# Dilated local attention with gating, then channel attention, with group norms

A Trainium2 kernel in raw Bass, and a series of changes to it. Each change is traced through the code, then its result is given.

The kernel runs five engine streams in one block and orders them by counted semaphores. Two phases of four batches are group-normalised and projected to q, k and v through banks of `ps`. `multiply_qk`, `sum_scores`, a softmax and `spread` then form a 3x3 attention at dilations 1, 2, 4 and 8, whose products `multiply_pv` writes and GpSimd and VectorE add up. Twelve chunks per phase pass from `spread` to `multiply_pv` through `ps`, alternating between banks 0-1 and banks 2-3 under `spread_ready` and `pv_ready`. `restore` puts the sums back into channel order for a first residual, after which four groups of two batches go through a second norm, a channel attention and a second residual. `keep_clock` issues filler matmuls that keep the tensor engine busy.

## The inputs

The reference program's inputs, by name, type and shape:

~~~text
x: float32 [8, 128, 16, 16]
L0_conv_w_qkv: float32 [384, 128]
L0_conv_w_gate: float32 [4, 128]
L0_conv_b_gate: float32 [4]
L1_conv_W_qkv: float32 [128, 128]
L1_conv_b_qkv: float32 [128]
L1_conv_W_proj: float32 [128, 128]
L1_conv_b_proj: float32 [128]
~~~

## The kernel

This version passes the check below.

~~~python
from contextlib import ExitStack
import concourse.bass as bass
from concourse import mybir
P = 128
B, H, W = 8, 16, 16
N = H * W
DIL = (1, 2, 4, 8)
ND = len(DIL)
CD = P // ND
HEADS = 2
HD = CD // HEADS
KK = 9
PHASES = 2
SLOTS = B // PHASES
QP = N // 4
QR = H // 4
GC = 4
H1 = 4
HD1 = P // H1
PAD = [d if d < 4 else 0 for d in DIL]
ROWS = [H + 2 * p for p in PAD]
EPS = 1e-5
SCALE0 = float(HD) ** -0.5
SCALE1 = float(N) ** -0.5
CENTRE_FIRST = (1, 0, 2)
GB = 2
GROUPS = B // GB
NORM_ON_ACT = (4, 6, 1, 3, 5, 7)
NORM_ON_DVE = (2, 3)
POOL_SUMS = (ND, 2)
RSQRT_AFTER = ((1, 0, 4), (1, 1, 0))
F32 = mybir.dt.float32
ALU = mybir.AluOpType
ACT = mybir.ActivationFunctionType
AX = mybir.AxisListType
W_QKV, W_GATE, W_1T, W_PT, W_B1, W_BP, W_BG, W_END = 0, 384, 388, 516, 644, 645, 646, 650
C_ID, C_GRP, C_RED, C_BLK, C_DIL, C_END = 0, 128, 256, 384, 512, 516
def columns(d, ci):
    co = (ci - 1) * d
    return max(0, -co), min(W, W - co), co
def pieces(s):
    d = DIL[s]
    if PAD[s]:
        return [(3, 0, 1, 0, 0, 0, d, H)]
    return [(1, 1, 0, 0, 0, 0, 0, H), (2, 0, 2, d, -d, 0, d, H - d)]
def row_offsets(s, j):
    if PAD[s]:
        return 0, 3
    return (0 if QR * j >= DIL[s] else 1), (3 if QR * j + DIL[s] < H else 2)
def additions(s):
    pairs = [(3 * ci + 1, 3 * ci + ri) for ci, ri in ((1, 0), (0, 0), (1, 2), (0, 2), (2, 0))]
    pairs += [(4, 1), (7, 8), (4, 7)]
    after = [None, None, 0, 1, None, 3, 4, 6]
    return [(t, a, f) for (t, a), f in zip(pairs, after)]
ADDS = len(additions(0))
ADD_NEEDS = (1, 2, 2, 2, 3, 3, 3, 3)
def valid_rows(s, ri):
    if PAD[s]:
        return 0, H
    ro = (ri - 1) * DIL[s]
    return max(0, -ro), min(H, H - ro)
def view(t, offset, dims, p0=0, parts=P):
    step = t[:].ap[0][0]
    return bass.AP(t, p0 * step + offset, [[step, parts]] + [list(x) for x in dims if x[1] > 1])
def build(nc, x, wpack, consts, selc, out):
    with ExitStack() as ctx:
        def sb(name, shape, dtype=F32):
            return ctx.enter_context(nc.sbuf_tensor(name, shape, dtype))
        def sem(name):
            return ctx.enter_context(nc.semaphore(name))
        xt = sb("xt", [P, B, N])
        xn = sb("xn", [P, B, N])
        wp = sb("wp", [P, W_END])
        cs = sb("cs", [P, C_END])
        sel = sb("sel", [P, 2, ND, P])
        q = sb("q", [P, ND, PHASES, N])
        k = [sb(f"k{s}", [P, PHASES, ROWS[s], W]) for s in range(ND)]
        v = [sb(f"v{s}", [P, PHASES, ROWS[s], W]) for s in range(ND)]
        qk = [sb(f"qk{s}", [P, KK, N]) for s in range(ND)]
        pv = [sb(f"pv{s}", [P, KK, N]) for s in range(ND)]
        acc = sb("acc", [P, PHASES, ND, N])
        shifted = sb("shifted", [P, KK, QP])
        expd = sb("expd", [P, KK, QP])
        prob = sb("prob", [P, PHASES, KK, QP])
        smax = sb("smax", [P, QP])
        ssum = sb("ssum", [P, QP])
        srec = sb("srec", [P, QP])
        sums = sb("sums", [P, B, 2])
        sums1 = sb("sums1", [P, B, 2])
        gst = sb("gst", [P, B, 2])
        gsq = sb("gsq", [P, B])
        gvar = sb("gvar", [P, B])
        mhalf = sb("mhalf", [P, B])
        rstd = sb("rstd", [P, B])
        nbias = sb("nbias", [P, B])
        warm = sb("warm", [P, 1])
        pooled = sb("pooled", [P, B])
        pexp = sb("pexp", [P, PHASES, P])
        glog = sb("glog", [P, PHASES, ND])
        gsh = sb("gsh", [P, PHASES, ND])
        gex = sb("gex", [P, PHASES, ND])
        gpick = sb("gpick", [P, PHASES, ND])
        gmax = sb("gmax", [P, PHASES])
        minus = sb("minus", [P, 1])
        per_n = sb("per_n", [P, 1])
        signs = sb("signs", [P, 2])
        gtwo = sb("gtwo", [P, PHASES, ND // 2])
        gsum = sb("gsum", [P, PHASES])
        grec = sb("grec", [P, PHASES])
        gsel = sb("gsel", [P, PHASES])
        gate = sb("gate", [P, PHASES])
        x1 = sb("x1", [P, B, N])
        xn1 = sb("xn1", [P, GROUPS, GB, N])
        pT = sb("pT", [P, GROUPS, GB * 2, P])
        amax = sb("amax", [P, GROUPS, GB])
        ash = sb("ash", [P, GROUPS, GB, HD1])
        aex = sb("aex", [P, GROUPS, GB, HD1])
        asum = sb("asum", [P, GROUPS, GB])
        arec = sb("arec", [P, GROUPS, GB])
        ablk = sb("ablk", [P, GROUPS, GB, P])
        mT = sb("mT", [P, GROUPS, GB, P])
        p1 = sb("p1", [P, GROUPS, GB, N])
        ps = ctx.enter_context(nc.psum_tensor("ps", [P, 8, 512], F32))
        SC = (4, 6)
        ST = 7
        PROJ_BANKS = (0, 1, 2, 3, 6)
        IDLE_BANK = 5
        BANK = (4, 6, 0, 2)
        Q_IN_PSUM = [(0, s, PHASES - 1) for s in range(2, ND)]
        def q_columns(s):
            return 512 * SC[0] + N * (s % 2)
        x_loaded = [sem(f"x_loaded{i}") for i in range(4)]
        w_loaded = sem("w_loaded")
        c_loaded = sem("c_loaded")
        grp_loaded = sem("grp_loaded")
        sel_zeroed = sem("sel_zeroed")
        sel_loaded = sem("sel_loaded")
        halo_zeroed = sem("halo_zeroed")
        dve_settled = sem("dve_settled")
        cells_set = sem("cells_set")
        sum_ready = sem("sum_ready")
        square_ready = sem("square_ready")
        gstats_ready = sem("gstats_ready")
        nbias_ready = sem("nbias_ready")
        var_ready = sem("var_ready")
        rstd_ready = sem("rstd_ready")
        pool_settled = sem("pool_settled")
        xn_ready = sem("xn_ready")
        xn_act_ready = sem("xn_act_ready")
        pexp_ready = sem("pexp_ready")
        glog_ready = sem("glog_ready")
        gate_ready = sem("gate_ready")
        gshift_ready = sem("gshift_ready")
        gexp_ready = sem("gexp_ready")
        proj_ready = sem("proj_ready")
        proj_copied = sem("proj_copied")
        q_ready = sem("q_ready")
        qk_ready = sem("qk_ready")
        scores_ready = sem("scores_ready")
        shift_ready = sem("shift_ready")
        exp_ready = sem("exp_ready")
        prob_ready = sem("prob_ready")
        spread_ready = sem("spread_ready")
        pv_ready = sem("pv_ready")
        added = sem("added")
        dve_added = sem("dve_added")
        restored = sem("restored")
        xn1_act_ready = sem("xn1_act_ready")
        xn1_ready = sem("xn1_ready")
        pT_ready = sem("pT_ready")
        pT_copied = sem("pT_copied")
        att_ready = sem("att_ready")
        ashift_ready = sem("ashift_ready")
        aexp_ready = sem("aexp_ready")
        ablk_ready = sem("ablk_ready")
        mT_ready = sem("mT_ready")
        mT_copied = sem("mT_copied")
        p1_ready = sem("p1_ready")
        p1_copied = sem("p1_copied")
        fin_ready = sem("fin_ready")
        out_ready = sem("out_ready")
        out_stored = sem("out_stored")
        ident = cs[:, C_ID:C_ID + P]
        def group(g):
            first = PHASES * GB * (g % 2) + g // 2
            return slice(first, first + PHASES * (GB - 1) + 1, PHASES)
        def batch(g, i):
            return group(g).start + PHASES * i
        tiles = []
        for ph in range(PHASES):
            tiles += [(kind, s, ph) for s in range(ND) for kind in (0, 1) if (kind, s, ph) not in Q_IN_PSUM]
            tiles += [(2, s, ph) for s in range(ND)]
        def of_phase(ph):
            return slice(ph, B, PHASES)
        def operands(ph, s, n, target, slot):
            ci, ri = divmod(slot, 3)
            c0, c1, _ = columns(DIL[s], ci)
            r0, r1 = valid_rows(s, ri)
            def rect(t):
                return t.rearrange("p (r c) -> p r c", c=W)[:, r0:r1, c0:c1]
            o = rect(acc[:, ph, s, :] if target == 4 else pv[s][:, target, :])
            a = rect(pv[s][:, 4, :]) if n == 0 and PAD[s] else o
            return o, a, rect(pv[s][:, slot, :])
        block = ctx.enter_context(nc.Block())
        @block.sync
        def _(sp):
            xv = x.rearrange("b c n -> c b n")
            for i in range(4):
                first = B // 2 * (i % 2) + i // 2
                bs = slice(first, first + PHASES + 1, PHASES)
                sp.dma_start(xt[:, bs, :], xv[:, bs, :]).then_inc(x_loaded[i], 16)
            sp.dma_start(wp[:], wpack).then_inc(w_loaded, 16)
            sp.wait_ge(sel_zeroed, 1)
            for j in range(4):
                sp.dma_start(sel[32 * j:32 * j + 32, j % 2, :, :], selc).then_inc(sel_loaded, 16)
            for n in range(B):
                b = batch(n // GB, n % GB)
                sp.wait_ge(out_ready, n + 1)
                sp.dma_start(out[b], x1[:, b, :]).then_inc(out_stored, 16)
            sp.wait_ge(out_stored, 16 * B)
        @block.gpsimd
        def _(pool):
            for cell, value in ((mhalf, -0.5), (minus, -1.0), (per_n, 1.0 / N)):
                nc.gpsimd.memset(cell[:], value).then_inc(cells_set, 1)
            nc.gpsimd.memset(sel[:], 0.0).then_inc(sel_zeroed, 1)
            for s in range(ND):
                if PAD[s]:
                    for t in (k[s], v[s]):
                        for r in (0, PAD[s] + H):
                            last = nc.gpsimd.memset(t[:, :, r:r + PAD[s], :], 0.0)
            last.then_inc(halo_zeroed, 1)
            pool_done = [0]
            def link(ins):
                pool_done[0] += 1
                ins.then_inc(pool_settled, 1)
                pool.wait_ge(pool_settled, pool_done[0])
            pool.wait_ge(cells_set, 3)
            def rsqrt(n, bs):
                pool.wait_ge(var_ready, n + 1)
                nc.gpsimd.tensor_tensor(rstd[:, bs], gvar[:, bs], mhalf[:, bs], ALU.pow).then_inc(rstd_ready, 1)
            for ph in range(PHASES):
                rsqrt(ph, of_phase(ph))
            pool.wait_ge(nbias_ready, PHASES)
            link(nc.gpsimd.tensor_tensor(pooled[:], sums[:, :, 0], view(per_n, 0, [[0, B]]), ALU.mult))
            link(nc.gpsimd.tensor_tensor(pooled[:], pooled[:], rstd[:], ALU.mult))
            link(nc.gpsimd.tensor_tensor(pooled[:], pooled[:], nbias[:], ALU.add))
            for ph in range(PHASES):
                dst = pexp[:, ph, :].rearrange("p (i j h) -> p i j h", j=SLOTS, h=HEADS)
                nc.gpsimd.tensor_copy(dst, view(pooled, ph, [[0, P // (SLOTS * HEADS)], [PHASES, SLOTS], [0, HEADS]])
                                      ).then_inc(pexp_ready, 1)
            pool.wait_ge(gexp_ready, 1)
            pool.wait_ge(c_loaded, 32)
            nc.gpsimd.tensor_tensor(gpick[:], gex[:], view(cs, C_DIL, [[0, PHASES], [1, ND]]), ALU.mult)
            link(nc.gpsimd.tensor_tensor(gtwo[:], gex[:, :, 0:2], gex[:, :, 2:4], ALU.add))
            link(nc.gpsimd.tensor_tensor(gsum[:], gtwo[:, :, 0], gtwo[:, :, 1], ALU.add))
            link(nc.gpsimd.tensor_tensor(grec[:], gsum[:], view(minus, 0, [[0, PHASES]]), ALU.pow))
            link(nc.gpsimd.tensor_tensor(gpick[:, :, 0:2], gpick[:, :, 0:2], gpick[:, :, 2:4], ALU.add))
            link(nc.gpsimd.tensor_tensor(gsel[:], gpick[:, :, 0], gpick[:, :, 1], ALU.add))
            nc.gpsimd.tensor_tensor(gate[:], gsel[:], grec[:], ALU.mult).then_inc(gate_ready, 1)
            base = 0
            for ph in range(PHASES):
                for s in range(POOL_SUMS[ph]):
                    for n, (target, slot, after) in enumerate(additions(s)):
                        chunk = 12 * ph + 3 * s + ADD_NEEDS[n]
                        if n == 0 or ADD_NEEDS[n] > ADD_NEEDS[n - 1]:
                            pool.wait_ge(pv_ready, chunk)
                        if after is not None:
                            pool.wait_ge(added, base + after + 1)
                        o, a, b = operands(ph, s, n, target, slot)
                        nc.gpsimd.tensor_tensor(o, a, b, ALU.add).then_inc(added, 1)
                        if (ph, s, n) in RSQRT_AFTER:
                            g = RSQRT_AFTER.index((ph, s, n))
                            rsqrt(PHASES + g, group(g))
                    base += ADDS
            for g in range(len(RSQRT_AFTER), GROUPS):
                rsqrt(PHASES + g, group(g))
        @block.scalar
        def _(act):
            act.dma_start(cs[:, C_GRP:C_GRP + P], consts[:, C_GRP:C_GRP + P]).then_inc(grp_loaded, 16)
            act.wait_ge(cells_set, 1)
            nc.scalar.activation(warm[:], mhalf[:, 0:1], ACT.Exp)
            def square_sum(n):
                ph, j = divmod(n, SLOTS)
                b = PHASES * j + ph
                act.wait_ge(x_loaded[n // 2], 16)
                nc.scalar.activation(xn1[:, b // GB, b % GB, :], xt[:, b, :], ACT.Square,
                                     accum_out=sums[:, b, 1:2]).then_inc(square_ready, 1)
            def load_consts():
                act.dma_start(cs[:, C_ID:C_ID + P], consts[:, C_ID:C_ID + P]).then_inc(c_loaded, 16)
                act.dma_start(cs[:, C_RED:C_END], consts[:, C_RED:C_END]).then_inc(c_loaded, 16)
            def first_norm(b):
                act.wait_ge(nbias_ready, b % PHASES + 1)
                nc.scalar.activation(xn[:, b, :], xt[:, b, :], ACT.Identity, bias=nbias[:, b:b + 1],
                                     scale=rstd[:, b:b + 1]).then_inc(xn_act_ready, 1)
            def copy_tile(n):
                kind, s, ph = tiles[n]
                if n == 0:
                    act.wait_ge(halo_zeroed, 1)
                act.wait_ge(proj_ready, n + 1)
                src = ps[:, PROJ_BANKS[n % len(PROJ_BANKS)], 0:N]
                if kind == 0:
                    nc.scalar.copy(q[:, s, ph, :], src).then_inc(proj_copied, 1)
                else:
                    dst = (k, v)[kind - 1][s][:, ph, PAD[s]:PAD[s] + H, :]
                    nc.scalar.copy(dst, src.rearrange("p (r c) -> p r c", c=W)).then_inc(proj_copied, 1)
            def gate_exp():
                act.wait_ge(gshift_ready, 1)
                nc.scalar.activation(gex[:], gsh[:], ACT.Exp).then_inc(gexp_ready, 1)
            def softmax_exp(ph):
                act.wait_ge(shift_ready, ph + 1)
                if ph:
                    act.wait_ge(prob_ready, ph)
                nc.scalar.activation(expd[:], shifted[:], ACT.Exp, scale=SCALE0).then_inc(exp_ready, 1)
            def squares(g):
                for i in range(GB):
                    b = batch(g, i)
                    act.wait_ge(sum_ready, B + GB * g + i + 1)
                    nc.scalar.activation(pT[:, g, 2 * i:2 * i + 2, :].rearrange("p t n -> p (t n)"), x1[:, b, :],
                                         ACT.Square, accum_out=sums1[:, b, 1:2]).then_inc(square_ready, 1)
            def norm(g, i):
                act.wait_ge(nbias_ready, PHASES + g + 1)
                b = batch(g, i)
                nc.scalar.activation(xn1[:, g, i, :], x1[:, b, :], ACT.Identity, bias=nbias[:, b:b + 1],
                                     scale=rstd[:, b:b + 1]).then_inc(xn1_act_ready, 1)
            def copy_projection(g, i):
                act.wait_ge(p1_ready, GB * g + i + 1)
                nc.scalar.activation(p1[:, g, i, :], ps[:, BANK[g] + i, 0:N], ACT.Identity,
                                     bias=wp[:, W_B1:W_B1 + 1]).then_inc(p1_copied, 1)
            def copy_pT(g, i):
                act.wait_ge(pT_ready, GB * g + i + 1)
                nc.scalar.copy(pT[:, g, 2 * i:2 * i + 2, :].rearrange("p a n -> p (a n)"),
                               ps[:, BANK[g] + i, 0:N]).then_inc(pT_copied, 1)
            def attention_exp(g):
                act.wait_ge(ashift_ready, g + 1)
                nc.scalar.activation(aex[:, g], ash[:, g], ACT.Exp, scale=SCALE1).then_inc(aexp_ready, 1)
            def copy_fused(g, i):
                act.wait_ge(mT_ready, GB * g + i + 1)
                nc.scalar.copy(mT[:, g, i, :], ps[:, BANK[g] + i, 0:P]).then_inc(mT_copied, 1)
            for n in range(8):
                square_sum(n)
            first_norm(4)
            first_norm(6)
            for n in range(4):
                copy_tile(n)
            first_norm(1)
            first_norm(3)
            copy_tile(4)
            load_consts()
            copy_tile(5)
            copy_tile(6)
            first_norm(5)
            first_norm(7)
            for n in range(7, 11):
                copy_tile(n)
            gate_exp()
            for n in range(11, 18):
                copy_tile(n)
            softmax_exp(0)
            for n in range(18, len(tiles)):
                copy_tile(n)
            softmax_exp(1)
            squares(0)
            squares(1)
            for i in range(2):
                norm(0, i)
            for i in range(2):
                norm(1, i)
            for i in range(2):
                copy_projection(0, i)
            copy_projection(1, 0)
            for i in range(2):
                copy_pT(0, i)
            copy_projection(1, 1)
            for i in range(2):
                copy_pT(1, i)
            attention_exp(0)
            squares(2)
            attention_exp(1)
            copy_fused(0, 0)
            squares(3)
            copy_fused(0, 1)
            copy_fused(1, 0)
            for i in range(2):
                copy_projection(2, i)
            copy_fused(1, 1)
            for i in range(2):
                copy_pT(2, i)
            for i in range(2):
                copy_projection(3, i)
            attention_exp(2)
            for i in range(2):
                copy_pT(3, i)
            copy_fused(2, 0)
            attention_exp(3)
            copy_fused(2, 1)
            for i in range(2):
                copy_fused(3, i)
        @block.vector
        def _(dve):
            settled = [0]
            def link(ins):
                settled[0] += 1
                ins.then_inc(dve_settled, 1)
                dve.wait_ge(dve_settled, settled[0])
            link(nc.vector.memset(signs[:, 0:1], -1.0))
            link(nc.vector.memset(signs[:, 1:2], 1.0))
            t = qk[0][:].rearrange("p (a i) (r c) -> p a (i r) c", i=3, c=W)
            nc.vector.memset(t[:, 0, :, 0:DIL[0]], 0.0)
            link(nc.vector.memset(t[:, 2, :, W - DIL[0]:W], 0.0))
            def norm_variance(n, bs, bank):
                dve.wait_ge(gstats_ready, n + 1)
                count = len(range(B)[bs])
                link(nc.vector.tensor_tensor(gst[:, bs, :], ps[:, bank, 0:2 * count].rearrange("p (b t) -> p b t", t=2),
                                             view(signs, 0, [[0, count], [1, 2]]), ALU.mult))
                link(nc.vector.tensor_tensor(gsq[:, bs], gst[:, bs, 0], gst[:, bs, 0], ALU.mult))
                nc.vector.scalar_tensor_tensor(out=gvar[:, bs], in0=gst[:, bs, 1], scalar=EPS, in1=gsq[:, bs],
                                               op0=ALU.add, op1=ALU.subtract).then_inc(var_ready, 1)
            def norm_bias(n, bs):
                dve.wait_ge(rstd_ready, n + 1)
                nc.vector.tensor_tensor(nbias[:, bs], gst[:, bs, 0], rstd[:, bs], ALU.mult).then_inc(nbias_ready, 1)
            def first_variance(ph):
                norm_variance(ph, of_phase(ph), ST)
            def first_norm_bias(ph):
                norm_bias(ph, of_phase(ph))
            def second_variance(g):
                norm_variance(PHASES + g, group(g), BANK[g])
            def second_norm_bias(g):
                norm_bias(PHASES + g, group(g))
            def channel_sum(n):
                ph, j = divmod(n, SLOTS)
                b = PHASES * j + ph
                dve.wait_ge(x_loaded[n // 2], 16)
                nc.vector.tensor_reduce(sums[:, b, 0:1], xt[:, b, :], AX.X, ALU.add).then_inc(sum_ready, 1)
            def first_norm(b):
                dve.wait_ge(nbias_ready, b % PHASES + 1)
                nc.vector.tensor_scalar(xn[:, b, :], xt[:, b, :], rstd[:, b:b + 1], nbias[:, b:b + 1],
                                        ALU.mult, ALU.add).then_inc(xn_ready, 1)
            def gate_shift():
                dve.wait_ge(glog_ready, 1)
                link(nc.vector.tensor_tensor(glog[:], ps[:, ST, 32:32 + PHASES * ND].rearrange("p (h s) -> p h s", s=ND),
                                             view(wp, W_BG, [[0, PHASES], [1, ND]]), ALU.add))
                link(nc.vector.tensor_reduce(gmax[:], glog[:], AX.X, ALU.max))
                nc.vector.tensor_tensor(gsh[:], glog[:], view(gmax, 0, [[1, PHASES], [0, ND]]),
                                        ALU.subtract).then_inc(gshift_ready, 1)
            def multiply_qk(ph, s, ci):
                if ci == 0:
                    dve.wait_ge(proj_copied, tiles.index((1, s, ph)) + 1)
                if ph and ci == 0:
                    dve.wait_ge(scores_ready, s + 1)
                in_psum = (0, s, ph) in Q_IN_PSUM
                if in_psum and ci == 0:
                    dve.wait_ge(q_ready, len(Q_IN_PSUM))
                c0, c1, co = columns(DIL[s], ci)
                for n, ri, dri, r0, dr, a0, da, rows in pieces(s):
                    o = view(qk[s], (3 * ci + ri) * N + r0 * W + c0, [[dri * N + dr * W, n], [W, rows], [1, c1 - c0]])
                    a = view(ps if in_psum else q, (q_columns(s) if in_psum else (s * PHASES + ph) * N) + r0 * W + c0,
                             [[dr * W, n], [W, rows], [1, c1 - c0]])
                    b = view(k[s], (ph * ROWS[s] + a0) * W + c0 + co, [[da * W, n], [W, rows], [1, c1 - c0]])
                    last = nc.vector.tensor_tensor(o, a, b, ALU.mult)
                if ci == 2:
                    last.then_inc(qk_ready, 1)
            def softmax_shift(ph):
                dve.wait_ge(scores_ready, ND * (ph + 1))
                link(nc.vector.tensor_reduce(smax[:], view(ps, 512 * SC[ph], [[1, QP], [256, 3], [QP, 3]]), AX.XY, ALU.max))
                if ph:
                    dve.wait_ge(exp_ready, ph)
                nc.vector.tensor_tensor(shifted[:].rearrange("p (c r) n -> p c r n", r=3),
                                        view(ps, 512 * SC[ph], [[256, 3], [QP, 3], [1, QP]]),
                                        view(smax, 0, [[0, 3], [0, 3], [1, QP]]), ALU.subtract).then_inc(shift_ready, 1)
            def softmax_divide(ph):
                dve.wait_ge(exp_ready, ph + 1)
                link(nc.vector.tensor_reduce(ssum[:], view(expd, 0, [[1, QP], [QP, KK]]), AX.X, ALU.add))
                link(nc.vector.reciprocal(srec[:], ssum[:]))
                dve.wait_ge(gate_ready, 1)
                nc.vector.scalar_tensor_tensor(out=prob[:, ph, :, :], in0=expd[:], scalar=gate[:, ph:ph + 1],
                                               in1=view(srec, 0, [[0, KK], [1, QP]]), op0=ALU.mult, op1=ALU.mult
                                               ).then_inc(prob_ready, 1)
            def multiply_pv(ph, s, chunk):
                ci = CENTRE_FIRST[chunk]
                c = 12 * ph + 3 * s + chunk
                if chunk == 0:
                    dve.wait_ge(proj_copied, tiles.index((2, s, ph)) + 1)
                dve.wait_ge(spread_ready, c + 1)
                if ph and chunk == 0:
                    dve.wait_ge(added, ADDS * (s + 1))
                c0, c1, co = columns(DIL[s], ci)
                nc_ = c1 - c0
                for n, ri, dri, r0, dr, a0, da, rows in pieces(s):
                    o = view(pv[s], (3 * ci + ri) * N + r0 * W + c0, [[dri * N + dr * W, n], [W, rows], [1, nc_]])
                    if ci == 1 and n == 1:
                        o = view(acc, (ph * ND + s) * N, [[W, rows], [1, nc_]])
                    a = view(ps, 1024 * (c % 2) + 64 * r0 + W * ri + c0, [[W * dri + 64 * dr, n], [64, rows], [1, nc_]])
                    b = view(v[s], (ph * ROWS[s] + a0) * W + c0 + co, [[da * W, n], [W, rows], [1, nc_]])
                    last = nc.vector.tensor_tensor(o, a, b, ALU.mult)
                last.then_inc(pv_ready, 1)
            def add_neighbours(ph, s):
                done = ADDS * (s - POOL_SUMS[ph])
                for n, (target, slot, after) in enumerate(additions(s)):
                    if n == 0 or ADD_NEEDS[n] > ADD_NEEDS[n - 1]:
                        dve.wait_ge(pv_ready, 12 * ph + 3 * s + ADD_NEEDS[n])
                    if after is not None:
                        dve.wait_ge(dve_added, done + after + 1)
                    o, a, b = operands(ph, s, n, target, slot)
                    nc.vector.tensor_tensor(o, a, b, ALU.add).then_inc(dve_added, 1)
            def first_residual(g):
                for i in range(GB):
                    dve.wait_ge(restored, GB * g + i + 1)
                    b = batch(g, i)
                    nc.vector.scalar_tensor_tensor(out=x1[:, b, :], in0=ps[:, BANK[g] + i, 0:N], scalar=1.0,
                                                   in1=xt[:, b, :], op0=ALU.mult, op1=ALU.add,
                                                   accum_out=sums1[:, b, 0:1]).then_inc(sum_ready, 1)
            def attention_shift(g):
                dve.wait_ge(att_ready, g + 1)
                att = ps[:, BANK[g]:BANK[g] + GB, 0:HD1]
                link(nc.vector.tensor_reduce(amax[:, g], att, AX.X, ALU.max))
                nc.vector.tensor_tensor(ash[:, g], att, view(amax, GB * g, [[1, GB], [0, HD1]]),
                                        ALU.subtract).then_inc(ashift_ready, 1)
            def attention_divide(g):
                dve.wait_ge(aexp_ready, g + 1)
                link(nc.vector.tensor_reduce(asum[:, g], aex[:, g], AX.X, ALU.add))
                link(nc.vector.reciprocal(arec[:, g], asum[:, g]))
                for i in range(GB):
                    nc.vector.scalar_tensor_tensor(out=ablk[:, g, i, :].rearrange("p (h e) -> p h e", h=H1),
                                                   in0=view(aex, (GB * g + i) * HD1, [[0, H1], [1, HD1]]),
                                                   scalar=arec[:, g, i:i + 1], in1=view(cs, C_BLK, [[HD1, H1], [1, HD1]]),
                                                   op0=ALU.mult, op1=ALU.mult).then_inc(ablk_ready, 1)
            def second_residual(g, i):
                dve.wait_ge(fin_ready, GB * g + i + 1)
                b = batch(g, i)
                nc.vector.scalar_tensor_tensor(out=x1[:, b, :], in0=ps[:, BANK[g] + i, 0:N],
                                               scalar=wp[:, W_BP:W_BP + 1], in1=x1[:, b, :], op0=ALU.add,
                                               op1=ALU.add).then_inc(out_ready, 1)
            def norm(g, i):
                b = batch(g, i)
                dve.wait_ge(nbias_ready, PHASES + g + 1)
                nc.vector.tensor_scalar(xn1[:, g, i, :], x1[:, b, :], rstd[:, b:b + 1], nbias[:, b:b + 1],
                                        ALU.mult, ALU.add).then_inc(xn1_ready, 1)
            for n in range(5):
                channel_sum(n)
            first_variance(0)
            for n in range(5, 8):
                channel_sum(n)
            first_norm_bias(0)
            first_norm(0)
            first_norm(2)
            first_variance(1)
            first_norm_bias(1)
            for i in range(3):
                multiply_qk(0, 0, i)
            for i in range(3):
                multiply_qk(0, 1, i)
            for i in range(2):
                multiply_qk(0, 2, i)
            gate_shift()
            multiply_qk(0, 2, 2)
            for i in range(3):
                multiply_qk(0, 3, i)
            for i in range(2):
                multiply_qk(1, 0, i)
            softmax_shift(0)
            multiply_qk(1, 0, 2)
            multiply_qk(1, 1, 0)
            softmax_divide(0)
            for i in range(1, 3):
                multiply_qk(1, 1, i)
            multiply_qk(1, 2, 0)
            for i in range(3):
                multiply_pv(0, 0, i)
            for i in range(1, 3):
                multiply_qk(1, 2, i)
            for i in range(2):
                multiply_pv(0, 1, i)
            for i in range(3):
                multiply_qk(1, 3, i)
            multiply_pv(0, 1, 2)
            for i in range(3):
                multiply_pv(0, 2, i)
            softmax_shift(1)
            for i in range(2):
                multiply_pv(0, 3, i)
            softmax_divide(1)
            multiply_pv(0, 3, 2)
            for i in range(3):
                multiply_pv(1, 0, i)
            multiply_pv(1, 1, 0)
            first_residual(0)
            multiply_pv(1, 1, 1)
            second_variance(0)
            first_residual(1)
            multiply_pv(1, 1, 2)
            second_variance(1)
            for i in range(2):
                multiply_pv(1, 2, i)
            second_norm_bias(0)
            second_norm_bias(1)
            multiply_pv(1, 2, 2)
            multiply_pv(1, 3, 0)
            add_neighbours(1, 2)
            for i in range(1, 3):
                multiply_pv(1, 3, i)
            add_neighbours(1, 3)
            attention_shift(0)
            attention_shift(1)
            first_residual(2)
            attention_divide(0)
            first_residual(3)
            second_variance(2)
            attention_divide(1)
            second_norm_bias(2)
            second_variance(3)
            for i in range(2):
                norm(2, i)
            second_norm_bias(3)
            for i in range(2):
                norm(3, i)
            for i in range(2):
                second_residual(0, i)
            attention_shift(2)
            attention_divide(2)
            attention_shift(3)
            second_residual(1, 0)
            attention_divide(3)
            second_residual(1, 1)
            for i in range(2):
                second_residual(2, i)
            for i in range(2):
                second_residual(3, i)
        @block.tensor
        def _(pe):
            def mm(o, w, m, start=True, stop=True):
                return nc.tensor.matmul(o, w, m, start=start, stop=stop)
            def keep_clock(n, bank=IDLE_BANK):
                for _ in range(n):
                    mm(ps[:, bank, 0:P], xt[:, 0, 0:P], xt[:, 0, 0:P])
            def first_stats(ph):
                if ph == 0:
                    pe.wait_ge(grp_loaded, 16)
                else:
                    pe.wait_ge(var_ready, ph)
                pe.wait_ge(sum_ready, SLOTS * (ph + 1))
                pe.wait_ge(square_ready, SLOTS * (ph + 1))
                mm(ps[:, ST, 0:2 * SLOTS].rearrange("p (j t) -> p j t", t=2), cs[:, C_GRP:C_GRP + P],
                   sums[:, of_phase(ph), :]).then_inc(gstats_ready, 1)
            def project(n):
                kind, s, ph = tiles[n]
                if n == 0:
                    pe.wait_ge(w_loaded, 16)
                bank = PROJ_BANKS[n % len(PROJ_BANKS)]
                if n >= len(PROJ_BANKS):
                    pe.wait_ge(proj_copied, n - len(PROJ_BANKS) + 1)
                w0 = W_QKV + P * kind + CD * s
                for j in range(SLOTS):
                    b = PHASES * j + ph
                    if n % (3 * ND) == 0:
                        every = [PHASES * i + h for h in range(PHASES) for i in range(SLOTS)]
                        same = [x for x in every if (x in NORM_ON_ACT) == (b in NORM_ON_ACT)]
                        pe.wait_ge(xn_act_ready if b in NORM_ON_ACT else xn_ready, same.index(b) + 1)
                    last = mm(ps[32 * j:32 * j + 32, bank, 0:N], wp[:, w0:w0 + CD], xn[:, b, :])
                last.then_inc(proj_ready, 1)
            def project_query(s):
                pe.wait_ge(shift_ready, 1)
                for j in range(SLOTS):
                    last = mm(view(ps, q_columns(s), [[1, N]], 32 * j, 32), wp[:, W_QKV + CD * s:W_QKV + CD * s + CD],
                              xn[:, PHASES * j + PHASES - 1, :])
                last.then_inc(q_ready, 1)
            def gate_logits():
                pe.wait_ge(pexp_ready, PHASES)
                pe.wait_ge(var_ready, PHASES)
                for ph in range(PHASES):
                    last = mm(ps[:, ST, 32 + ND * ph:32 + ND * ph + ND], pexp[:, ph, :], wp[:, W_GATE:W_GATE + ND])
                last.then_inc(glog_ready, 1)
            def sum_scores(ph, s):
                if s == 0 and ph:
                    pe.wait_ge(proj_copied, len(tiles))
                    pe.wait_ge(gshift_ready, 1)
                if s == 0 and ph == 0:
                    pe.wait_ge(c_loaded, 32)
                pe.wait_ge(qk_ready, ND * ph + s + 1)
                w = cs[:, C_RED + 32 * s:C_RED + 32 * s + 32]
                for ci, n in ((0, 2), (2, 1)) if s == 0 else ((0, 1), (1, 1), (2, 1)):
                    c0, c1, _ = columns(DIL[s], ci) if s else (0, W, 0)
                    for j in range(4):
                        i0, i1 = row_offsets(s, j)
                        def dims(offset, slot):
                            if s == 0:
                                return [[offset, n], [slot, 3], [1, QP]]
                            return [[slot, i1 - i0], [W, QR], [1, c1 - c0]]
                        o = view(ps, 512 * SC[ph] + 256 * ci + QP * i0 + c0, dims(256, QP), 32 * j, 32)
                        m = view(qk[s], (3 * ci + i0) * N + QP * j + c0, dims(3 * N, N))
                        last = mm(o, w, m, start=(s == 0), stop=(s == ND - 1 and ci > 0))
                last.then_inc(scores_ready, 1)
            def spread(ph, s, chunk):
                ci = CENTRE_FIRST[chunk]
                c = 12 * ph + 3 * s + chunk
                if c % 12 == 0:
                    pe.wait_ge(prob_ready, ph + 1)
                if c == 0:
                    pe.wait_ge(sel_loaded, 64)
                    pe.wait_ge(proj_copied, len(tiles))
                if c >= 2:
                    pe.wait_ge(pv_ready, c - 1)
                c0, c1, _ = columns(DIL[s], ci)
                for j in (0, 2, 1, 3):
                    i0, i1 = row_offsets(s, j)
                    dims = lambda slot, row: [[slot, i1 - i0], [row, QR], [1, c1 - c0]]
                    o = view(ps, 1024 * (c % 2) + 64 * QR * j + W * i0 + c0, dims(W, 64))
                    half = 64 * (j // 2)
                    m = view(prob, (ph * KK + 3 * ci + i0) * QP + c0, dims(QP, W), half, 64)
                    last = mm(o, sel[half:half + 64, j % 2, s, :], m)
                last.then_inc(spread_ready, 1)
            def restore(g):
                ph, first = g // 2, GB * (g % 2)
                if g % 2 == 0:
                    pe.wait_ge(added, ADDS * sum(POOL_SUMS[:ph + 1]))
                    if POOL_SUMS[ph] < ND:
                        pe.wait_ge(dve_added, ADDS * (ND - POOL_SUMS[ph]))
                if ph == 0:
                    pe.wait_ge(shift_ready, g + 1)
                    pe.wait_ge(qk_ready, ND * PHASES)
                if g == 2:
                    pe.wait_ge(pv_ready, 12 * PHASES)
                for i in range(GB):
                    for s in range(ND):
                        last = mm(ps[32 * s:32 * s + 32, BANK[g] + i, 0:N],
                                  ident[:, 32 * (first + i):32 * (first + i) + 32], acc[:, ph, s, :])
                    last.then_inc(restored, 1)
            def group_stats(g):
                pe.wait_ge(sum_ready, B + GB * (g + 1))
                pe.wait_ge(square_ready, B + GB * (g + 1))
                mm(ps[:, BANK[g], 0:2 * GB].rearrange("p (i t) -> p i t", t=2), cs[:, C_GRP:C_GRP + P],
                   sums1[:, group(g), :]).then_inc(gstats_ready, 1)
            def project_second(g, i):
                if g in NORM_ON_DVE:
                    pe.wait_ge(xn1_ready, GB * (g - NORM_ON_DVE[0]) + i + 1)
                else:
                    pe.wait_ge(xn1_act_ready, GB * g + i + 1)
                mm(ps[:, BANK[g] + i, 0:N], wp[:, W_1T:W_1T + P], xn1[:, g, i, :]).then_inc(p1_ready, 1)
            def transpose(g, i):
                pe.wait_ge(p1_copied, GB * g + i + 1)
                for t in range(2):
                    last = nc.tensor.transpose(ps[:, BANK[g] + i, P * t:P * t + P],
                                               p1[:, g, i, P * t:P * t + P], ident)
                last.then_inc(pT_ready, 1)
            def attention(g):
                for i in range(GB):
                    pe.wait_ge(pT_copied, GB * g + i + 1)
                    for t in range(2):
                        for h in range(H1):
                            w = pT[:, g, 2 * i + t, HD1 * h:HD1 * h + HD1]
                            last = mm(ps[32 * h:32 * h + 32, BANK[g] + i, 0:HD1], w, w,
                                      start=(t == 0), stop=(t == 1))
                last.then_inc(att_ready, 1)
            def fuse(g, i):
                pe.wait_ge(ablk_ready, GB * g + i + 1)
                mm(ps[:, BANK[g] + i, 0:P], ablk[:, g, i, :], wp[:, W_PT:W_PT + P]).then_inc(mT_ready, 1)
            def finish(g, i):
                pe.wait_ge(mT_copied, GB * g + i + 1)
                mm(ps[:, BANK[g] + i, 0:N], mT[:, g, i, :], p1[:, g, i, :]).then_inc(fin_ready, 1)
            pe.wait_ge(x_loaded[0], 16)
            keep_clock(4)
            first_stats(0)
            keep_clock(5)
            first_stats(1)
            for n in range(11):
                project(n)
            gate_logits()
            sum_scores(0, 0)
            project(11)
            project(12)
            sum_scores(0, 1)
            project(13)
            project(14)
            for i in range(2, 4):
                sum_scores(0, i)
            for n in range(15, 18):
                project(n)
            for i in range(2, ND):
                project_query(i)
            for n in range(18, len(tiles)):
                project(n)
            sum_scores(1, 0)
            for i in range(2):
                spread(0, 0, i)
            keep_clock(3)
            spread(0, 0, 2)
            for i in range(2):
                spread(0, 1, i)
            sum_scores(1, 1)
            keep_clock(1)
            spread(0, 1, 2)
            spread(0, 2, 0)
            sum_scores(1, 2)
            keep_clock(1)
            for i in range(1, 3):
                spread(0, 2, i)
            sum_scores(1, 3)
            for i in range(2):
                spread(0, 3, i)
            keep_clock(2)
            spread(0, 3, 2)
            keep_clock(6)
            for i in range(3):
                spread(1, 0, i)
            spread(1, 1, 0)
            restore(0)
            spread(1, 1, 1)
            group_stats(0)
            restore(1)
            spread(1, 1, 2)
            group_stats(1)
            for i in range(2):
                spread(1, 2, i)
            keep_clock(2, BANK[1] + 1)
            spread(1, 2, 2)
            keep_clock(1, BANK[1] + 1)
            spread(1, 3, 0)
            for i in range(2):
                project_second(0, i)
            for i in range(2):
                project_second(1, i)
            for i in range(2):
                transpose(0, i)
            for i in range(1, 3):
                spread(1, 3, i)
            transpose(1, 0)
            attention(0)
            transpose(1, 1)
            attention(1)
            pe.wait_ge(pv_ready, 12 * PHASES)
            keep_clock(3, BANK[2])
            restore(2)
            restore(3)
            fuse(0, 0)
            group_stats(2)
            finish(0, 0)
            group_stats(3)
            fuse(0, 1)
            for i in range(2):
                fuse(1, i)
            finish(0, 1)
            for i in range(2):
                project_second(2, i)
            project_second(3, 0)
            for i in range(2):
                transpose(2, i)
            project_second(3, 1)
            attention(2)
            for i in range(2):
                transpose(3, i)
            finish(1, 0)
            attention(3)
            for i in range(2):
                fuse(2, i)
            finish(1, 1)
            for i in range(2):
                finish(2, i)
            for i in range(2):
                fuse(3, i)
            for i in range(2):
                finish(3, i)
def kernel(**inputs):
    import numpy as np
    import concourse.bacc as bacc
    from concourse.bass_utils import run_bass_kernel_spmd
    def get(name):
        return np.asarray(inputs[name])
    wpack = np.concatenate([
        get("L0_conv_w_qkv").T, get("L0_conv_w_gate").T, get("L1_conv_W_qkv").T, get("L1_conv_W_proj").T,
        get("L1_conv_b_qkv")[:, None], get("L1_conv_b_proj")[:, None],
        np.broadcast_to(get("L0_conv_b_gate"), (P, ND))], axis=1)
    p = np.arange(P)
    score = np.arange(32)
    head_of = 2 * (p // CD) + p % CD // HD
    reduce_ = np.zeros((P, ND, 32), np.float32)
    for s in range(ND):
        reduce_[p, s, 8 * s + head_of] = 1
    consts = np.concatenate([
        np.eye(P, dtype=np.float32), (p[:, None] // GC == p // GC).astype(np.float32) / (GC * N), reduce_.reshape(P, -1),
        (p[:, None] // HD1 == p // HD1).astype(np.float32),
        (p[:, None] % 32 // 8 == np.arange(ND)).astype(np.float32)], axis=1)
    selc = np.zeros((32, ND, P), np.float32)
    for s in range(ND):
        selc[:, s, :] = score[:, None] == 8 * s + head_of
    arrays = {"x_dram": np.ascontiguousarray(get("x").reshape(B, P, N)),
              "wpack_dram": np.ascontiguousarray(wpack), "consts_dram": np.ascontiguousarray(consts),
              "selc_dram": selc}
    nc = bacc.Bacc("TRN2", target_bir_lowering=False, num_devices=1)
    args = [nc.dram_tensor(n, a.shape, mybir.dt.from_np(a.dtype), kind="ExternalInput").ap() for n, a in arrays.items()]
    out = nc.dram_tensor("out_dram", (B, P, N), F32, kind="ExternalOutput").ap()
    build(nc, *args, out)
    r = run_bass_kernel_spmd(nc, [arrays], core_ids=[0])
    return r.results[0]["out_dram"].reshape(B, P, H, W)
~~~

## The check

Each version is built for the chip and then run in the instruction-level simulator with its race detector on. The run must end, and the outputs must be finite and agree with the reference within bounds. A version can fail by a data race (a PSUM bank conflict among them), a semaphore race, a deadlock, NaN or inf, wrong values, a read of memory that it has not written, or a refusal by the build. The simulator fills memory that was never written with NaN and refuses most reads of bytes that still belong to an earlier tile.

## Change 1, to the kernel above

~~~diff
--- before.py
+++ after.py
@@ -786,11 +786,9 @@
             for i in range(2):
                 spread(0, 1, i)
             sum_scores(1, 1)
-            keep_clock(1)
             spread(0, 1, 2)
             spread(0, 2, 0)
             sum_scores(1, 2)
-            keep_clock(1)
             for i in range(1, 3):
                 spread(0, 2, i)
             sum_scores(1, 3)
~~~

The change removes the two `keep_clock(1)` calls that follow `sum_scores(1, 1)` and `sum_scores(1, 2)` in the tensor engine's stream. Two things are to be checked: whether no later instruction relies on what those matmuls wrote to `IDLE_BANK` of `ps`, and whether `spread(0, 1, 2)` and `spread(0, 2, 1)` still wait through `pv_ready` until `multiply_pv` has read the columns they overwrite.

`keep_clock` issues `mm(ps[:, bank, 0:P], xt[:, 0, 0:P], xt[:, 0, 0:P])` with no wait and no `then_inc`, and `IDLE_BANK` is 5. The queries held in `ps` from `q_columns` fill bank 4, and the phase-1 scores being accumulated at that time lie in banks 6 and 7. The next reader of bank 5 is `first_residual(0)`, which waits for `restored` at 1 and 2. Before that, `restore(0)` with `i` = 1 writes columns 0 to 255 of bank 5 on all four 32-partition strips with `start=True`, which overwrites. So what the two fillers left there reaches no instruction.

`spread(0, 1, 2)` is chunk `c` = 5 and `spread(0, 2, 1)` is chunk 7. Both write from column 1024, banks 2 and 3. `pe.wait_ge(pv_ready, c - 1)` holds them for 4 and 6. VectorE runs `multiply_pv` in chunk order and raises `pv_ready` once per call, so 4 covers chunks 0 to 3 and 6 covers chunks 0 to 5. The previous chunks in those banks are 3 and 5, and both have been read.

Verdict: it passes the check.

Result: the version passed the check.

## Change 2, to the kernel above

~~~diff
--- before.py
+++ after.py
@@ -126,9 +126,6 @@
         PROJ_BANKS = (0, 1, 2, 3, 6)
         IDLE_BANK = 5
         BANK = (4, 6, 0, 2)
-        Q_IN_PSUM = [(0, s, PHASES - 1) for s in range(2, ND)]
-        def q_columns(s):
-            return 512 * SC[0] + N * (s % 2)
         x_loaded = [sem(f"x_loaded{i}") for i in range(4)]
         w_loaded = sem("w_loaded")
         c_loaded = sem("c_loaded")
@@ -154,7 +151,6 @@
         gexp_ready = sem("gexp_ready")
         proj_ready = sem("proj_ready")
         proj_copied = sem("proj_copied")
-        q_ready = sem("q_ready")
         qk_ready = sem("qk_ready")
         scores_ready = sem("scores_ready")
         shift_ready = sem("shift_ready")
@@ -188,8 +184,7 @@
             return group(g).start + PHASES * i
         tiles = []
         for ph in range(PHASES):
-            tiles += [(kind, s, ph) for s in range(ND) for kind in (0, 1) if (kind, s, ph) not in Q_IN_PSUM]
-            tiles += [(2, s, ph) for s in range(ND)]
+            tiles += [(kind, s, ph) for s in range(ND) for kind in (0, 1)] + [(2, s, ph) for s in range(ND)]
         def of_phase(ph):
             return slice(ph, B, PHASES)
         def operands(ph, s, n, target, slot):
@@ -356,7 +351,7 @@
             for n in range(11, 18):
                 copy_tile(n)
             softmax_exp(0)
-            for n in range(18, len(tiles)):
+            for n in range(18, 24):
                 copy_tile(n)
             softmax_exp(1)
             squares(0)
@@ -447,14 +442,10 @@
                     dve.wait_ge(proj_copied, tiles.index((1, s, ph)) + 1)
                 if ph and ci == 0:
                     dve.wait_ge(scores_ready, s + 1)
-                in_psum = (0, s, ph) in Q_IN_PSUM
-                if in_psum and ci == 0:
-                    dve.wait_ge(q_ready, len(Q_IN_PSUM))
                 c0, c1, co = columns(DIL[s], ci)
                 for n, ri, dri, r0, dr, a0, da, rows in pieces(s):
                     o = view(qk[s], (3 * ci + ri) * N + r0 * W + c0, [[dri * N + dr * W, n], [W, rows], [1, c1 - c0]])
-                    a = view(ps if in_psum else q, (q_columns(s) if in_psum else (s * PHASES + ph) * N) + r0 * W + c0,
-                             [[dr * W, n], [W, rows], [1, c1 - c0]])
+                    a = view(q, (s * PHASES + ph) * N + r0 * W + c0, [[dr * W, n], [W, rows], [1, c1 - c0]])
                     b = view(k[s], (ph * ROWS[s] + a0) * W + c0 + co, [[da * W, n], [W, rows], [1, c1 - c0]])
                     last = nc.vector.tensor_tensor(o, a, b, ALU.mult)
                 if ci == 2:
@@ -580,14 +571,15 @@
                 multiply_pv(0, 3, i)
             softmax_divide(1)
             multiply_pv(0, 3, 2)
-            for i in range(3):
+            for i in range(2):
                 multiply_pv(1, 0, i)
+            first_residual(0)
+            multiply_pv(1, 0, 2)
             multiply_pv(1, 1, 0)
-            first_residual(0)
-            multiply_pv(1, 1, 1)
             second_variance(0)
             first_residual(1)
-            multiply_pv(1, 1, 2)
+            for i in range(1, 3):
+                multiply_pv(1, 1, i)
             second_variance(1)
             for i in range(2):
                 multiply_pv(1, 2, i)
@@ -629,9 +621,11 @@
         def _(pe):
             def mm(o, w, m, start=True, stop=True):
                 return nc.tensor.matmul(o, w, m, start=start, stop=stop)
-            def keep_clock(n, bank=IDLE_BANK):
+            def keep_clock(n, shifted=0):
+                if shifted:
+                    pe.wait_ge(shift_ready, shifted)
                 for _ in range(n):
-                    mm(ps[:, bank, 0:P], xt[:, 0, 0:P], xt[:, 0, 0:P])
+                    mm(ps[:, IDLE_BANK, 0:P], xt[:, 0, 0:P], xt[:, 0, 0:P])
             def first_stats(ph):
                 if ph == 0:
                     pe.wait_ge(grp_loaded, 16)
@@ -657,12 +651,6 @@
                         pe.wait_ge(xn_act_ready if b in NORM_ON_ACT else xn_ready, same.index(b) + 1)
                     last = mm(ps[32 * j:32 * j + 32, bank, 0:N], wp[:, w0:w0 + CD], xn[:, b, :])
                 last.then_inc(proj_ready, 1)
-            def project_query(s):
-                pe.wait_ge(shift_ready, 1)
-                for j in range(SLOTS):
-                    last = mm(view(ps, q_columns(s), [[1, N]], 32 * j, 32), wp[:, W_QKV + CD * s:W_QKV + CD * s + CD],
-                              xn[:, PHASES * j + PHASES - 1, :])
-                last.then_inc(q_ready, 1)
             def gate_logits():
                 pe.wait_ge(pexp_ready, PHASES)
                 pe.wait_ge(var_ready, PHASES)
@@ -716,7 +704,6 @@
                         pe.wait_ge(dve_added, ADDS * (ND - POOL_SUMS[ph]))
                 if ph == 0:
                     pe.wait_ge(shift_ready, g + 1)
-                    pe.wait_ge(qk_ready, ND * PHASES)
                 if g == 2:
                     pe.wait_ge(pv_ready, 12 * PHASES)
                 for i in range(GB):
@@ -772,17 +759,11 @@
             project(14)
             for i in range(2, 4):
                 sum_scores(0, i)
-            for n in range(15, 18):
-                project(n)
-            for i in range(2, ND):
-                project_query(i)
-            for n in range(18, len(tiles)):
+            for n in range(15, 24):
                 project(n)
             sum_scores(1, 0)
-            for i in range(2):
+            for i in range(3):
                 spread(0, 0, i)
-            keep_clock(3)
-            spread(0, 0, 2)
             for i in range(2):
                 spread(0, 1, i)
             sum_scores(1, 1)
@@ -794,25 +775,22 @@
             for i in range(1, 3):
                 spread(0, 2, i)
             sum_scores(1, 3)
-            for i in range(2):
+            for i in range(3):
                 spread(0, 3, i)
-            keep_clock(2)
-            spread(0, 3, 2)
-            keep_clock(6)
-            for i in range(3):
+            keep_clock(2, 1)
+            keep_clock(3, 1)
+            for i in range(2):
                 spread(1, 0, i)
+            restore(0)
+            spread(1, 0, 2)
             spread(1, 1, 0)
-            restore(0)
-            spread(1, 1, 1)
             group_stats(0)
             restore(1)
-            spread(1, 1, 2)
+            for i in range(1, 3):
+                spread(1, 1, i)
             group_stats(1)
-            for i in range(2):
+            for i in range(3):
                 spread(1, 2, i)
-            keep_clock(2, BANK[1] + 1)
-            spread(1, 2, 2)
-            keep_clock(1, BANK[1] + 1)
             spread(1, 3, 0)
             for i in range(2):
                 project_second(0, i)
@@ -826,8 +804,6 @@
             attention(0)
             transpose(1, 1)
             attention(1)
-            pe.wait_ge(pv_ready, 12 * PHASES)
-            keep_clock(3, BANK[2])
             restore(2)
             restore(3)
             fuse(0, 0)
~~~

The change projects every query through `copy_tile` into `q`, dropping `Q_IN_PSUM` and `q_ready`, and moves `restore`, `first_residual` and the `keep_clock` fillers. Two things are to be checked: whether every `keep_clock` write to `IDLE_BANK` follows the reads of phase-0 scores by `softmax_shift(0)`, and whether the new places of `restore(0)` and `first_residual(0)` let every engine's waits be met.

Phase-0 scores start at column `512 * SC[0]`, and their third part (`ci` = 2) lies in bank 5. Nine fillers precede `sum_scores(0, 0)`, which overwrites that part on the same engine with `start=True`. The two `keep_clock(1)` calls follow `spread(0, 0, 0)`, which waits for `prob_ready` at 1. `softmax_divide(0)` raises that behind `exp_ready`, which stands behind `shift_ready`, raised by the last read in `softmax_shift(0)`. The remaining five wait for `shift_ready` at 1 directly. All sixteen avoid the reads.

`restore(0)` waits for `added` at 32. GpSimd's 32 phase-0 additions need `pv_ready` up to 12, which `multiply_pv(0, 3, 2)` supplies before phase 1.

`first_residual(0)` follows `multiply_pv(1, 0, 0)` and `multiply_pv(1, 0, 1)`, whose spreads, chunks 12 and 13, are issued before `restore(0)`. Then `spread(1, 0, 2)` and `spread(1, 1, 0)` need `pv_ready` at 13 and 14, already raised. `group_stats(0)` needs `sum_ready` and `square_ready` at 10, supplied by `first_residual(0)` and `squares(0)`. `restore(1)` needs `shift_ready` at 2, and chunks 16 and 17 need `pv_ready` at 15 and 16, raised before `second_variance(0)`. Every wait is met.

Verdict: it passes the check.

Result: the version passed the check.

## Change 3, on top of change 2

This one passes the check and is taken as given; later changes start from it.

~~~diff
--- before.py
+++ after.py
@@ -72,7 +72,7 @@
         xn = sb("xn", [P, B, N])
         wp = sb("wp", [P, W_END])
         cs = sb("cs", [P, C_END])
-        sel = sb("sel", [P, 2, ND, P])
+        sel = sb("sel", [P, 4, ND, P])
         q = sb("q", [P, ND, PHASES, N])
         k = [sb(f"k{s}", [P, PHASES, ROWS[s], W]) for s in range(ND)]
         v = [sb(f"v{s}", [P, PHASES, ROWS[s], W]) for s in range(ND)]
@@ -767,11 +767,9 @@
             for i in range(2):
                 spread(0, 1, i)
             sum_scores(1, 1)
-            keep_clock(1)
             spread(0, 1, 2)
             spread(0, 2, 0)
             sum_scores(1, 2)
-            keep_clock(1)
             for i in range(1, 3):
                 spread(0, 2, i)
             sum_scores(1, 3)
~~~

## Change 4, on top of change 3

~~~diff
--- before.py
+++ after.py
@@ -72,7 +72,7 @@
         xn = sb("xn", [P, B, N])
         wp = sb("wp", [P, W_END])
         cs = sb("cs", [P, C_END])
-        sel = sb("sel", [P, 4, ND, P])
+        sel = sb("sel", [P, ND, P])
         q = sb("q", [P, ND, PHASES, N])
         k = [sb(f"k{s}", [P, PHASES, ROWS[s], W]) for s in range(ND)]
         v = [sb(f"v{s}", [P, PHASES, ROWS[s], W]) for s in range(ND)]
@@ -130,7 +130,6 @@
         w_loaded = sem("w_loaded")
         c_loaded = sem("c_loaded")
         grp_loaded = sem("grp_loaded")
-        sel_zeroed = sem("sel_zeroed")
         sel_loaded = sem("sel_loaded")
         halo_zeroed = sem("halo_zeroed")
         dve_settled = sem("dve_settled")
@@ -205,9 +204,8 @@
                 bs = slice(first, first + PHASES + 1, PHASES)
                 sp.dma_start(xt[:, bs, :], xv[:, bs, :]).then_inc(x_loaded[i], 16)
             sp.dma_start(wp[:], wpack).then_inc(w_loaded, 16)
-            sp.wait_ge(sel_zeroed, 1)
             for j in range(4):
-                sp.dma_start(sel[32 * j:32 * j + 32, j % 2, :, :], selc).then_inc(sel_loaded, 16)
+                sp.dma_start(sel[32 * j:32 * j + 32, :, :], selc).then_inc(sel_loaded, 16)
             for n in range(B):
                 b = batch(n // GB, n % GB)
                 sp.wait_ge(out_ready, n + 1)
@@ -217,7 +215,6 @@
         def _(pool):
             for cell, value in ((mhalf, -0.5), (minus, -1.0), (per_n, 1.0 / N)):
                 nc.gpsimd.memset(cell[:], value).then_inc(cells_set, 1)
-            nc.gpsimd.memset(sel[:], 0.0).then_inc(sel_zeroed, 1)
             for s in range(ND):
                 if PAD[s]:
                     for t in (k[s], v[s]):
@@ -480,7 +477,7 @@
                     o = view(pv[s], (3 * ci + ri) * N + r0 * W + c0, [[dri * N + dr * W, n], [W, rows], [1, nc_]])
                     if ci == 1 and n == 1:
                         o = view(acc, (ph * ND + s) * N, [[W, rows], [1, nc_]])
-                    a = view(ps, 1024 * (c % 2) + 64 * r0 + W * ri + c0, [[W * dri + 64 * dr, n], [64, rows], [1, nc_]])
+                    a = view(ps, 64 * (c % 2) + 128 * r0 + W * ri + c0, [[W * dri + 128 * dr, n], [128, rows], [1, nc_]])
                     b = view(v[s], (ph * ROWS[s] + a0) * W + c0 + co, [[da * W, n], [W, rows], [1, nc_]])
                     last = nc.vector.tensor_tensor(o, a, b, ALU.mult)
                 last.then_inc(pv_ready, 1)
@@ -688,13 +685,12 @@
                 if c >= 2:
                     pe.wait_ge(pv_ready, c - 1)
                 c0, c1, _ = columns(DIL[s], ci)
-                for j in (0, 2, 1, 3):
+                for j in range(4):
                     i0, i1 = row_offsets(s, j)
                     dims = lambda slot, row: [[slot, i1 - i0], [row, QR], [1, c1 - c0]]
-                    o = view(ps, 1024 * (c % 2) + 64 * QR * j + W * i0 + c0, dims(W, 64))
-                    half = 64 * (j // 2)
-                    m = view(prob, (ph * KK + 3 * ci + i0) * QP + c0, dims(QP, W), half, 64)
-                    last = mm(o, sel[half:half + 64, j % 2, s, :], m)
+                    o = view(ps, 512 * j + 64 * (c % 2) + W * i0 + c0, dims(W, 128))
+                    m = view(prob, (ph * KK + 3 * ci + i0) * QP + c0, dims(QP, W), 32 * j, 32)
+                    last = mm(o, sel[32 * j:32 * j + 32, s, :], m)
                 last.then_inc(spread_ready, 1)
             def restore(g):
                 ph, first = g // 2, GB * (g % 2)
~~~

The change drops the zeroed planes of `sel`, makes each `spread` matmul contract 32 partitions, and gives each `j` its own bank of `ps` with alternate chunks interleaved inside it. Two things are to be checked: whether matmul operands of `sel` and `prob` may start at every partition `32 * j`, and whether `spread` never writes a bank while `multiply_pv` reads the previous chunk there.

The four loads fill `sel[32 * j:32 * j + 32, :, :]`, all 128 partitions, and `sel_loaded` at 64 precedes chunk 0. `spread` takes 32 partitions of `sel` and of `prob` from 32 * `j`, that is 0, 32, 64 or 96. The Trainium skill's TensorE page names these four as the row positions of a tile, so the operands are legal, and the four row tiles write four different banks.

The output now starts at `512 * j + 64 * (c % 2) + W * i0 + c0`, with rows 128 columns apart. Chunks of both parities therefore lie in banks 0 to 3, 64 columns apart. `spread(0, 0, 0)` raises `spread_ready` to 1, and `multiply_pv(0, 0, 0)` starts reading banks 0 to 3 on all partitions. `spread(0, 0, 1)` is next on the tensor engine with `c` = 1, and `if c >= 2:` skips its `pv_ready` wait.

Its matmul for `j` = 0 writes bank 0 while VectorE may still be reading chunk 0 there. The Trainium skill's PSUM page counts two engines on one bank and quadrant as a collision even at disjoint columns, and colliding reads return wrong data on the chip.

Verdict: it fails with a data race.

Result: the version failed with a data race.

~~~text
PsumBankConflict: PSUM bank conflict (core 0): DVE READ(ps) and the earlier PE WRITE(ps) both use PSUM bank 0, partitions 0-31, and nothing orders them: the earlier instruction is PE instruction #166 and engine DVE is only synchronized with PE instructions through #165. Two engines may not access one 2048-byte PSUM bank within the same 32-partition quadrant at the same time, reads included and whether or not their bytes overlap (here partitions 0-127 on PE and 0-127 on DVE): the bank is one single-ported RAM per partition and the hardware does not arbitrate. On trn2 the NEFF runs to completion and NRT reports TRAINIUM_NC_ERROR_TYPE_PSUM_COLLISION (NRT_EXEC_COMPLETED_WITH_ERR, code 1004), a colliding read can return corrupted data and a colliding Activation or DVE write is mostly dropped; measured for every pairing of a PE write, an Activation read or write and a DVE read or write in one block, clean across quadrants and across banks. Order the two with a semaphore wait, or put them on different banks. (neuron-cc's scheduler fences such pairs, in a pass concourse does not run; Tile serializes the accesses to each PSUM bank.)
[cut]
~~~
